# A change to a kernel

A Trainium2 kernel in raw Bass. Each change is traced through the code before it is run; then its result is given, and at the end why.

## The inputs

From the reference program:

~~~python
kernel_name = 'mk_adaln_d1_jaxref_r4_3610c8'
_drawn_inputs = setup_inputs
def setup_inputs(seed: int=0):
    np.random.seed(seed)
    _w = jnp.asarray
    def _L0_attn_setup():
        import jax, jax.numpy as jnp
        import numpy as np
        DIM = 256
        HEADS = 16
        HEAD_DIM = DIM // HEADS
        BLOCK = 32
        FEAT = 128
        EPS = 1e-08
        key = jax.random.key(seed)
        ks = jax.random.split(key, 5)
        b, n = (4, 1024)
        x = jax.random.normal(ks[0], (b, n, DIM), dtype=jnp.float32)
        Wqkv = jax.random.normal(ks[1], (DIM, 3 * DIM), dtype=jnp.float32) / np.sqrt(DIM)
        proj = jax.random.normal(ks[2], (HEADS, HEAD_DIM, FEAT), dtype=jnp.float32) / np.sqrt(HEAD_DIM)
        Wout = jax.random.normal(ks[3], (DIM, DIM), dtype=jnp.float32) / np.sqrt(DIM)
        bout = jnp.zeros((DIM,), dtype=jnp.float32)
        return {'x': x, 'Wqkv': Wqkv, 'proj': proj, 'Wout': Wout, 'bout': bout}
    _L0_attn_in = _L0_attn_setup()
    def _L0_ffn_setup():
        import jax, jax.numpy as jnp
        import numpy as np
        D_MODEL, FF_DIM = (256, 512)
        N_SHARED, N_ROUTED, TOP_K = (1, 8, 2)
        BATCH, SEQ = (2, 512)
        key = jax.random.key(seed)
        ks = jax.random.split(key, 8)
        init = lambda k, shape: jax.random.normal(k, shape, jnp.float32) * 0.02
        x = jax.random.normal(ks[0], (BATCH, SEQ, D_MODEL), jnp.float32)
        Wg = init(ks[1], (D_MODEL, N_ROUTED))
        Ws1 = init(ks[2], (D_MODEL, FF_DIM))
        Ws3 = init(ks[3], (D_MODEL, FF_DIM))
        Ws2 = init(ks[4], (FF_DIM, D_MODEL))
        We1 = init(ks[5], (N_ROUTED, D_MODEL, FF_DIM))
        We3 = init(ks[6], (N_ROUTED, D_MODEL, FF_DIM))
        We2 = init(ks[7], (N_ROUTED, FF_DIM, D_MODEL))
        return {'x': x, 'Wg': Wg, 'Ws1': Ws1, 'Ws3': Ws3, 'Ws2': Ws2, 'We1': We1, 'We3': We3, 'We2': We2}
    _L0_ffn_in = _L0_ffn_setup()
    _L0_c = _w((lambda *s: np.random.randn(*s).astype(np.float32) * 0.05)(8, 256))
    _L0_wmod = _w((lambda *s: np.random.randn(*s).astype(np.float32) * 0.05)(256, 6 * 256) * 256 ** (-0.5))
    _d = {'L0_attn_x': _L0_attn_in['x'], 'L0_attn_Wqkv': _L0_attn_in['Wqkv'], 'L0_attn_proj': _L0_attn_in['proj'], 'L0_attn_Wout': _L0_attn_in['Wout'], 'L0_attn_bout': _L0_attn_in['bout'], 'L0_ffn_Wg': _L0_ffn_in['Wg'], 'L0_ffn_Ws1': _L0_ffn_in['Ws1'], 'L0_ffn_Ws3': _L0_ffn_in['Ws3'], 'L0_ffn_Ws2': _L0_ffn_in['Ws2'], 'L0_ffn_We1': _L0_ffn_in['We1'], 'L0_ffn_We3': _L0_ffn_in['We3'], 'L0_ffn_We2': _L0_ffn_in['We2'], 'L0_c': _L0_c, 'L0_wmod': _L0_wmod}
    _x0 = _d['L0_attn_x']
    _d['L0_attn_x'] = jax.random.normal(jax.random.fold_in(jax.random.key(seed), 1), (8, 1024, 256), dtype=_x0.dtype)
    del _x0
    return _d
def setup_inputs(seed=0):
    import zlib
    import numpy as np
    out = dict(_drawn_inputs(seed))
    spreads = {'L0_attn_bout': (0.0, 0.332)}
    factors = {'L0_attn_proj': 8.0,
     'L0_ffn_Wg': 8.0,
     'L0_ffn_Ws1': 8.0,
     'L0_ffn_Ws3': 8.0,
     'L0_ffn_Ws2': 8.0,
     'L0_ffn_We1': 8.0,
     'L0_ffn_We3': 8.0,
     'L0_ffn_We2': 8.0}
    for name, (base, spread) in spreads.items():
        noise = np.random.default_rng([zlib.crc32(name.encode()), seed]).standard_normal(out[name].shape)
        drawn = base * np.exp(spread * noise) if base else spread * noise
        out[name] = jnp.asarray(drawn.astype(out[name].dtype))
    for name, factor in factors.items():
        out[name] = (out[name] * factor).astype(out[name].dtype)
    return out
~~~

## The kernel

This version passes the check below. Parts that the changes do not touch are left out, as marked.

~~~python
from contextlib import ExitStack
import concourse.bass as bass
from concourse import mybir
F32 = mybir.dt.float32
F16 = mybir.dt.float16
I32 = mybir.dt.int32
ALU = mybir.AluOpType
ACT = mybir.ActivationFunctionType
AX = mybir.AxisListType.X
P = 128
EPS_LN = 1e-5
EPS_Z = 1e-8
# ... lines 13 to 18 left out
def adaln_kernel(nc, x, wqkv, proj, wout, bout, wg, wexp, c, wmod, out):
    T, D = x.shape
    NBATCH = c.shape[0]
    H, DH, FEAT = proj.shape
    NE = wg.shape[1]
    GT = 512
    NT = GT // P
    G = T // GT
# ... lines 27 to 29 left out
    PAIRS = H // 2
# ... lines 31 to 35 left out
    GR = 256
    RT = GR // P
    FC = FF // P
    REGION = T + GR
    NG1 = 2 * T // GR + NE
    NG2 = T // GR
    DUMP = NE * REGION
    assert GT * 2 == T // NBATCH and G % 2 == 0 and NG1 % 2 == 0 and EW == 3072
    assert WCOLS == (NE + 1) * EW and WPIECE * 2 * G == WCOLS
    hx = nc.dram_tensor("h_by_expert", (DUMP + GR, 2 * D), F16).ap()
    hs = nc.dram_tensor("h_by_token", (T, 2 * D), F16).ap()
    x1d = nc.dram_tensor("x_after_attention", (T, D), F32).ap()
    yx = nc.dram_tensor("y_by_group", (NG1 * GR, D), F32).ap()
    modd = nc.dram_tensor("modulation_rows", (NBATCH, 5, D), F32).ap()
    ctx = ExitStack()
    with ctx:
        keep, phase = ExitStack(), ExitStack()
        ctx.enter_context(keep)
        def sb(name, shape, dt, stack=None):
            return (stack or phase).enter_context(nc.sbuf_tensor(name, shape, dt))
        def sem(name):
            return ctx.enter_context(nc.semaphore(name))
# ... lines 58 to 64 left out
        tab_e = sb("tab_e", [1, NG1], I32, keep)
        tab_r = sb("tab_r", [1, NG1], I32, keep)
# ... lines 67 to 72 left out
        xin = sb("xin", [P, NT, D], F32)
        hT = sb("hT", [P, KC, GT], F32)
        qk = sb("qk", [P, 4, 2, GT], F16)
        stk = sb("stk", [P, 2, PAIRS, GT], F16)
        v_sb = sb("v_sb", [P, 2, NT, H, VW], F32)
        feat = sb("feat", [P, 4, GT], F32)
        att = sb("att", [P, 2, GT], F32)
        o_sb = sb("o_sb", [P, H, NT, VW], F32)
        on = sb("on", [P, NT, D], F32)
        tT = sb("tT", [P, KC, GT], F32)
# ... lines 83 to 91 left out
        st6 = sb("st6", [P, 2, NT, 6], F32)
        mv = sb("mv", [P, 2, NT, 2], F32)
        rstd = sb("rstd", [P, 2, NT, 2], F32)
        vn = sb("vn", [P, 2, NT, 2], F32)
# ... lines 96 to 108 left out
        wmod_sb = stk[:, :, :, :].rearrange("p a b c -> p (a b c)").bitcast(F32)[:, 0:KC * 6 * D] \
# ... lines 110 to 118 left out
        pj = xin[0:DH, :, :].rearrange("p a b -> p (a b)")
        pj2 = x1[0:DH, :, :].rearrange("p a b -> p (a b)")
        halves = [hl[0:DH, :, :].rearrange("p a b -> p (a b)"),
                  feat[0:DH, :, :].rearrange("p a b -> p (a b)").bitcast(F16)[:, 0:2 * 8 * FEAT]]
        iota_i = row_all[:, 0:NE, :].rearrange("p a b -> p (a b)")
        tab = stk[:, :, :, :].rearrange("p a b c -> p (a b c)").bitcast(F32)
        phase.close()
        ph2 = ExitStack()
# ... lines 127 to 133 stand in the diff
        gy = sb("gy", [P, 2, RT, 2, D], F32, ph2)
        acc = sb("acc", [P, 2, RT, D], F32, ph2)
        x1b = sb("x1b", [P, 2, RT, D], F32, ph2)
        row_cur = sb("row_cur", [P, 2, RT * 2], I32, ph2)
        gb_sb = sb("gb_sb", [P, NBATCH, D], F32, ph2)
        rows_f = sb("rows_f", [P, 2, 2 * T // P], F32, ph2)
        ph2.close()
        ps = ctx.enter_context(nc.psum_tensor("ps", [P, 8, 512], F32))
        misc = ps[:, 7, :]
        feat_bank = lambda h, k: (6, 2)[h % 2] if k else h % 2
        names = [
            "consts_ready", "pst_cleared", "weights_in", "proj_hi", "proj_lo", "cT_psum", "cT_ready",
            "mod_psum", "mod_chain", "mod_rows", "modT_psum", "modT_ready", "stk_ones", "prep_stored",
            "x_loaded", "stats_chain", "moments1", "moments2", "pow1_done", "pow2_done", "rstd1_ready", "rstd2_ready", "xn_ready", "misc_filled", "misc_drained", "qk_hi",
# ... lines 148 to 157 left out
        S = {n: sem(n) for n in names}
        hrow_loaded = [S["hrow0_loaded"], S["hrow1_loaded"]]
        stack_loaded = [S["stack0_loaded"], S["stack1_loaded"]]
        def use(step, what):
            if isinstance(step, int):
# ... lines 163 to 179 left out
        def group_steps(eng, first, count, step):
            step(first, first // 2, 0, 0, True, False)
            with eng.Fori(0, (count - 2) // 2) as i:
                step(i * 2 + (1 + first), i + first // 2, i * 2 + 1, 1, False, False)
                step(i * 2 + (2 + first), i + (first // 2 + 1), i * 2 + 2, 0, False, False)
            step(first + count - 1, (first + count) // 2 - 1, count - 1, 1, False, True)
        def wait_apart(eng, s, value):
            if not isinstance(value, int):
# ... lines 188 to 201 left out
        def _(sp):
            for dst, src in ((wmod_sb, wmod.rearrange("(c p) n -> p c n", p=P)),
# ... lines 204 to 209 left out
                if len(dst.shape) == 2 and len(src.shape) == 3:
                    dst = dst.rearrange("d (h f) -> d h f", f=FEAT)
                sp.dma_start(dst, src).then_inc(S["weights_in"], 16)
            sp.wait_ge(S["pst_cleared"], 1)
            for half in range(2):
                sp.wait_ge(S["proj_lo"], half + 1)
                src = halves[half].rearrange("d (w h f) -> d w h f", w=2, f=FEAT)
                for hp in range(2):
                    for lane, w in ((0, 0), (2, 0), (4, 1)):
                        r = DH * (lane + hp)
                        sp.dma_start(pst[r:r + DH, half * 8 + hp:half * 8 + 8:2, :],
                                     src[:, w, hp:8:2, :]).then_inc(S["prep_stored"], 16)
            sp.wait_ge(S["mod_rows"], 1)
# ... lines 223 to 225 left out
            def load_weights(s, r):
                sp.dma_start(wst[:, :], wexp[:, bass.ds(s * (2 * WPIECE) + r * WPIECE, WPIECE)]) \
                    .then_inc(S["w_loaded"], 16)
            def load_stack(g, ch):
                wait_apart(sp, S["misc_drained"], use(g, f"F.k{ch}") + 1)
                for a in range(4):
                    for r, w in ((0, 0), (1, 1), (2, 0)):
                        sp.dma_start(stk[32 * r:32 * r + 32, :, 4 * ch + a, :],
                                     qk[32 * a:32 * a + 32, 2 * ch:2 * ch + 2, w, :]) \
                            .then_inc(stack_loaded[ch], 16)
            def back_loads(b, batch):
                sp.dma_start(x1[:, :, :], x[bass.ds(b * GT, GT), :].rearrange("(t p) d -> p t d", p=P)) \
                    .then_inc(S["xres_loaded"], 16)
                sp.dma_start(mod[:, :, :].rearrange("p r d -> p (r d)"),
                             modd[bass.ds(batch, 1), 0:4, :].rearrange("a r d -> a (r d)")
                             .to_broadcast([P, 4 * D])).then_inc(S["mod_loaded"], 16)
            def store_x1(b):
                wait_apart(sp, S["x1_ready"], 2 * b + 2)
                sp.dma_start(x1d[bass.ds(b * GT, GT), :].rearrange("(t p) d -> p t d", p=P), x1[:, :, :]) \
                    .then_inc(S["x1_stored"], 16)
            def store_hl(b):
                wait_apart(sp, S["hl_ready"], 2 * b + 3)
                sp.dma_start(hs[bass.ds(b * GT, GT), :].rearrange("(t p) d -> p t d", p=P), hl[:, :, :]) \
# ... lines 249 to 270 left out
            sp.wait_ge(S["stk_ones"], 1)
# ... lines 272 to 278 left out
            for e in range(NE):
                row = sp.value_load(tab_z[0:1, e:e + 1], min_val=0, max_val=DUMP - GR)
                sp.dma_start(hx[bass.ds(row, GR), :].rearrange("(t p) d -> p t d", p=P),
                             zeros[:, :].unsqueeze(1).to_broadcast([P, RT, 2 * D])).then_inc(S["zero_filled"], 16)
            sp.dma_start(hx[DUMP:DUMP + GR, :].rearrange("(t p) d -> p t d", p=P),
# ... lines 284 to 286 left out
            def load_rows(j, loc, par, first, routed):
                if not (routed and first):
                    wait_apart(sp, S["tr_filled"], j - 1)
                if routed:
                    row = sp.value_load(tab_r[0:1, bass.ds(loc, 1)], min_val=0, max_val=DUMP)
                    src = hx[bass.ds(row, GR), :]
                else:
                    src = hs[bass.ds(loc * GR, GR), :]
                sp.dma_start(hrow[:, par, :, :], src.rearrange("(t p) d -> p t d", p=P)) \
                    .then_inc(hrow_loaded[par], 16)
# ... lines 297 to 309 stand in the diff
            pool.memset(small[:, 5:6], 0.0).then_inc(S["hl_ready"], 1)
            pool.memset(ident[:, :], 0.0)
            pool.memset(ident16[:, :], 0.0)
            pool.memset(tri[:, :], 1.0)
            pool.memset(mask[:, :], 1.0)
            pool.memset(ones16[:, :], 1.0)
# ... lines 316 to 333 left out
            pool.affine_select(out=mv4, in_=mv4, compare_op=ALU.is_ge, fill=0.0, base=BLOCK - 1,
                               pattern=[[BLOCK, P // BLOCK], [0, BLOCK]], channel_multiplier=-1)
            pool.iota(iota_i[:, 0:NE], pattern=[[REGION, NE]], base=0, channel_multiplier=0)
            pool.iota(iota_i[:, NE:2 * NE], pattern=[[-1, NE]], base=NE, channel_multiplier=0)
            pool.iota(tab_r[0:1, :], pattern=[[1, NG1]], base=0, channel_multiplier=0) \
                .then_inc(S["consts_ready"], 1)
# ... lines 340 to 348 stand in the diff
                pool.tensor_tensor(rstd[:, which, t0:t1, 0], vn[:, which, t0:t1, 0], half_[:, t0:t1], ALU.pow) \
                    .then_inc(S[f"pow{k}_done"], 1)
# ... lines 351 to 356 stand in the diff
                pool.tensor_tensor(wlo[:, at], wst[:, :], whi[:, at], ALU.subtract).then_inc(S["w_lo"], 1)
            def residual_rows(b):
                pool.wait_ge(S["xres_loaded"], 16 * b + 16)
                pool.wait_ge(S["mod_loaded"], 16 * b + 16)
                pool.tensor_tensor(x1[:, :, :], x1[:, :, :], mod[:, 1:2, :].to_broadcast([P, NT, D]), ALU.add) \
                    .then_inc(S["xres_ready"], 1)
            def finish_rows(b):
                for hf in range(2):
                    inverse_std(1, 2 * hf, 2 * hf + 2, 2 * b + hf + 1)
                for hf in range(2):
                    rows = on[:, 2 * hf:2 * hf + 2, :]
                    pool.wait_ge(S["z_ready"], 2 * b + hf + 1)
                    pool.tensor_tensor(rows, rows, mod[:, 2:3, :].to_broadcast([P, 2, D]), ALU.mult) \
                        .then_inc(S["zmul_ready"], 1)
                    pool.wait_ge(S["zmul_ready"], 2 * b + hf + 1)
                    pool.tensor_tensor(rows, rows, mod[:, 3:4, :].to_broadcast([P, 2, D]), ALU.add) \
# ... lines 373 to 378 left out
            def scatter_rows(b):
                wait_apart(pool, S["rows_ready"], b + 1)
                wait_apart(pool, S["hl_ready"], 2 * b + 3)
                for t in range(NT):
                    for k in range(2):
                        pool.indirect_dma_start(
                            out=hx, out_offset=bass.IndirectOffsetOnAxis(ap=row_now[:, t, k:k + 1], axis=0),
                            in_=hl[:, t, :], in_offset=None).then_inc(S["scattered"], 16)
                wait_apart(pool, S["scattered"], 16 * 2 * NT * (b + 1))
            def step(g, par, back, front, *_):
                if front:
                    inverse_std(0, 0, NT, g + 2)
                if back:
                    residual_rows(g - 1)
                split_weights(g, 0)
                if back:
                    finish_rows(g - 1)
# ... lines 396 to 402 stand in the diff
            scatter_rows(G - 1)
            after_phase_a(pool)
            for n in range(2):
                pool.memset(small[:, 1:2], 0.0).then_inc(S["ysb_free"], 1)
                pool.wait_ge(S["ysb_free"], n + 1)
            def store_y(j, loc, par):
                pool.wait_ge(S["y_copied"], j + 1)
                pool.dma_start(yx[bass.ds(loc * GR, GR), :].rearrange("(t p) d -> p t d", p=P), ysb[:, par, :, :]) \
# ... lines 411 to 414 left out
            def routed(j, j2, loc, par, first, last):
                if not first:
                    store_y(j - 1, loc - 1, 1 - par)
                if last:
                    store_y(j, loc, par)
            group_steps(pool, 0, NG1, routed)
            pool.wait_ge(S["y_stored"], 16 * NG1)
            pool.wait_ge(S["rows_moved"], 1)
            def fetch(loc, par):
                pool.tensor_copy(row_cur[:, par, :],
                                 row_all[:, bass.ds(loc * RT, RT), :].rearrange("p t k -> p (t k)")) \
                    .then_inc(S["rowcur_ready"], 1)
                pool.dma_start(x1b[:, par, :, :], x1d[bass.ds(loc * GR, GR), :]
                               .rearrange("(t p) d -> p t d", p=P)).then_inc(S["x1b_loaded"], 16)
                wait_apart(pool, S["rowcur_ready"], loc + 1)
                for t in range(RT):
                    for k in range(2):
                        pool.indirect_dma_start(
                            out=gy[:, par, t, k, :], out_offset=None, in_=yx,
                            in_offset=bass.IndirectOffsetOnAxis(ap=row_cur[:, par, 2 * t + k:2 * t + k + 1], axis=0)
                        ).then_inc(S["gathered"], 16)
            def store_out(loc, par):
                pool.wait_ge(S["acc_ready"], loc + 1)
                pool.dma_start(out[bass.ds(loc * GR, GR), :].rearrange("(t p) d -> p t d", p=P), acc[:, par, :, :]) \
                    .then_inc(S["out_stored"], 16)
            def shared(j, j2, loc, par, first, last):
                if not first:
                    store_out(loc - 1, 1 - par)
                    pool.wait_ge(S["out_stored"], 16 * loc)
                if not last:
                    pool.wait_ge(S["gathered"], 64 * (loc + 1))
                    pool.wait_ge(S["x1b_loaded"], 16 * (loc + 1))
                    fetch(loc + 1, 1 - par)
                if last:
                    store_out(loc, par)
            fetch(0, 0)
            group_steps(pool, NG1, NG2, shared)
# ... lines 452 to 460 stand in the diff
            act.wait_ge(S["modT_psum"], 1)
            act.activation(modT[:, :, :, :].rearrange("p a b c -> p (a b c)"),
# ... lines 463 to 471 stand in the diff
                    ins = act.activation(xin[:, t, :], xin[:, t, :], ACT.Identity,
                                         scale=rstd[:, 0, t, 0:1], bias=rstd[:, 0, t, 1:2])
                ins.then_inc(S["xn_ready"], 1)
            def read_scratch(s, what):
                wait_apart(act, S["misc_filled"], use(s, what) + 1)
            def front_piece(s, what, batch, vpar):
                read_scratch(s, what)
                if what[:4] == "F.hT":
                    cc = int(what[4])
                    act.activation(hT[:, cc, :], misc, ACT.Identity,
                                   scale=modT[:, 1, cc, bass.ds(batch, 1)], bias=modT[:, 0, cc, bass.ds(batch, 1)]) \
                        .then_inc(S["misc_drained"], 1)
                elif what[:3] == "F.v":
                    tp = int(what[3])
                    act.activation(v_sb[:, vpar, 2 * tp:2 * tp + 2, :, 0:DH].rearrange("p t h d -> p (t h) d"),
                                   misc.rearrange("p (t d) -> p t d", d=DH), ACT.Copy) \
                        .then_inc(S["misc_drained"], 1)
                else:
                    jj = ["F.q0", "F.k0", "F.q1", "F.k1"].index(what)
                    if not (isinstance(s, int) and s < 0):
                        act.wait_ge(stack_loaded[jj // 2], 16 * 12 * (s + 1))
                    act.activation(qk[:, jj, 0, :], misc, ACT.Copy).then_inc(S["qk_hi"], 1)
            def back_piece(s, what):
                if what[:4] in ("B.oT", "B.nT"):
                    read_scratch(s, what)
                    act.activation(tT[:, int(what[4]), :], misc, ACT.Copy).then_inc(S["misc_drained"], 1)
# ... lines 498 to 507 left out
            def hi(b, hf):
                act.wait_ge(S["h2_ready"], 2 * b + hf + 1)
                act.activation(hl[:, 2 * hf:2 * hf + 2, 0:D], on[:, 2 * hf:2 * hf + 2, :], ACT.Copy) \
                    .then_inc(S["hi_ready"], 1)
            def exps(g, h):
                for k in range(2):
                    b = 2 * (h % 2) + k
                    act.wait_ge(S["feat_psum"], 32 * g + 2 * h + k + 1)
                    if k == 0 and not (isinstance(g, int) and g == 0 and h < 2):
                        act.wait_ge(S["scores_done"], 16 * g + h - 1)
                    act.activation(feat[:, b, :], ps[:, feat_bank(h, k), :], ACT.Exp, bias=small[:, 0:1]) \
                        .then_inc(S["exp_ready"], 1)
            def copy_o(g, pair):
                act.wait_ge(S["av_done"], 16 * g + 2 * pair + 2)
                act.activation(o_sb[:, 2 * pair:2 * pair + 2, :, :].rearrange("p h t v -> p (h t v)"),
                               ps[:, 5, 0:2 * NT * VW], ACT.Copy).then_inc(S["o_copied"], 1)
            def weights(g, r):
                act.wait_ge(S["w_loaded"], 32 * g + 16 * r + 16)
                act.activation(wst[:, :], wst[:, :], ACT.Copy, scale=WSCALE).then_inc(S["w_scaled"], 1)
                act.wait_ge(S["w_scaled"], 2 * g + r + 1)
                act.activation(whi[:, bass.ds(g * (2 * WPIECE) + r * WPIECE, WPIECE)], wst[:, :], ACT.Copy) \
                    .then_inc(S["w_hi"], 1)
            def step(g, par, back, front, batch_b, batch_f):
                if front:
                    load_x(g + 1)
                for h in range(H):
# ... lines 534 to 547 left out
                    for half in (0, 0.5):
                        for what, at in PLAN:
                            if at == h + half and what[0] == "F" and front:
                                front_piece(g, what, batch_f, 1 - par)
                            if at == h + half and what[0] == "B" and back:
                                back_piece(g, what)
                        if half == 0 and h % 2 == 0:
                            if h:
# ... lines 556 to 562 stand in the diff
            exps(0, 0)
            steps(act, step)
            copy_o(G - 1, PAIRS - 1)
            for what in ("B.oT0", "B.oT1"):
                back_piece(G, what)
            z(G - 1, 0)
            z(G - 1, 1)
            hi(G - 1, 0)
            hi(G - 1, 1)
            for what in ("B.nT0", "B.nT1", "B.route"):
                back_piece(G, what)
            after_phase_a(act)
            def hidden(j, par):
                for hf in range(2):
# ... lines 577 to 584 stand in the diff
                act.wait_ge(S["ysb_free"], j + 1)
                act.activation(ysb[:, par, :, :], ps[:, 4 + par, :].rearrange("p (t d) -> p t d", d=D),
                               ACT.Copy).then_inc(S["y_copied"], 1)
            def routed(j, j2, loc, par, first, last):
# ... lines 589 to 598 stand in the diff
        def _(dve):
            def chain(name, start=0):
                count = [start]
                def link(ins):
                    count[0] = count[0] + 1
                    ins.then_inc(S[name], 1)
                    wait_apart(dve, S[name], count[0])
                return link
            dve.wait_ge(S["weights_in"], 16 * 8)
            for half, src in enumerate((pj, pj2)):
# ... lines 609 to 614 stand in the diff
            link(dve.tensor_copy(m8[:, 0, :], mp[:, 0, :]))
            link(dve.tensor_scalar(m8[:, 1, :], mp[:, 1, :], 1.0, None, ALU.add))
            link(dve.tensor_scalar(rows8[:, 2, :], mp[:, 4, :], 1.0, HSCALE, ALU.add, ALU.mult))
            link(dve.tensor_scalar(rows8[:, 3, :], mp[:, 3, :], HSCALE, None, ALU.mult))
            for n, dst in ((2, rows8[:, 0, :]), (5, gb8)):
                link(dve.tensor_scalar(m8[:, 2, :], mp[:, n, :], 0.0, 2.0, ALU.is_ge, ALU.mult))
                link(dve.tensor_scalar(m8[:, 2, :], m8[:, 2, :], 1.0, None, ALU.subtract))
                link(dve.tensor_scalar(m8[:, 3, :], mp[:, n, :], -1.0, None, ALU.mult))
                link(dve.tensor_tensor(m8[:, 3, :], m8[:, 3, :], mp[:, n, :], ALU.max))
                link(dve.tensor_scalar(m8[:, 3, :], m8[:, 3, :], 0.25, None, ALU.max))
                link(dve.tensor_tensor(dst, m8[:, 2, :], m8[:, 3, :], ALU.mult))
# ... lines 626 to 647 stand in the diff
                dve.tensor_tensor(qk[:, jj, 1, :], misc, qk[:, jj, 0, :], ALU.subtract) \
                    .then_inc(S["misc_drained"], 1)
            def features(g, h, k):
                b = 2 * (h % 2) + k
                dve.wait_ge(S["exp_ready"], 32 * g + 2 * h + k + 1)
                dve.scalar_tensor_tensor(feat[:, b, :], feat[:, b, :], 1.0, ps[:, feat_bank(h, k), :], ALU.min, ALU.max) \
                    .then_inc(S["feat_ready"], 1)
            def mask_scores(g, h):
                dve.wait_ge(S["scores_done"], 16 * g + h + 1)
                if not (isinstance(g, int) and g == 0 and h < 2):
                    dve.wait_ge(S["av_done"], 16 * g + h - 1)
                dve.tensor_tensor(att[:, h % 2, :].rearrange("p (t q) -> p t q", t=NT),
                                  ps[:, 3 + h % 2, :].rearrange("p (t q) -> p t q", t=NT),
                                  mask[:, :].unsqueeze(1).to_broadcast([P, NT, P]), ALU.mult) \
                    .then_inc(S["att_ready"], 1)
            def normalise(b):
                dve.wait_ge(S["o_copied"], PAIRS * b + PAIRS)
                wait_apart(dve, S["hl_ready"], 2 * b + 1)
                link = chain("den_chain", 2 * b)
                den = rden[:, :].rearrange("p (h t) -> p h t", t=NT)
                link(dve.tensor_scalar(den, o_sb[:, :, :, DH], EPS_Z, None, ALU.add))
                link(dve.reciprocal(rden[:, :], rden[:, :]))
                for t in range(NT):
                    ins = dve.tensor_tensor(on[:, t, :].rearrange("p (h d) -> p h d", d=DH), o_sb[:, :, t, 0:DH],
                                            den[:, :, t].unsqueeze(2).to_broadcast([P, H, DH]), ALU.mult)
                ins.then_inc(S["on_ready"], 1)
            def residual(b, s, hf):
# ... lines 675 to 677 left out
                dve.tensor_tensor(xg, misc.rearrange("p (t d) -> p t d", d=D),
                                  mod[:, 0:1, :].to_broadcast([P, 2, D]), ALU.mult).then_inc(S["misc_drained"], 1)
                dve.wait_ge(S["misc_drained"], use(s, f"B.wo{hf}") + 1)
                rows = x1[:, 2 * hf:2 * hf + 2, :]
                dve.tensor_tensor(rows, rows, xg, ALU.add).then_inc(S["x1_ready"], 1)
            def stats2(b, hf):
                dve.wait_ge(S["x1_ready"], 2 * b + hf + 1)
                stats(x1, 1, range(2 * hf, 2 * hf + 2), chain("stats2_chain", 4 * b + 2 * hf))
            def route(b, s, part):
# ... lines 687 to 690 left out
                link = chain("route_chain", ROUTE * b + 2 * part)
# ... lines 692 to 695 left out
                if part == 0:
                    link(dve.tensor_scalar(gates, gates, 1.0, None, ALU.add))
# ... lines 698 to 701 left out
                elif part < 7 and step_of_k == 1:
                    link(dve.tensor_tensor(cmp_[:, :, :], cmp_[:, :, :], revb, ALU.mult))
                    signal(dve.tensor_reduce(key[:, k, :], cmp_[:, :, :], AX, ALU.max))
                elif part < 7:
                    link(dve.tensor_tensor(oh[:, k, :, :], revb, three(key[:, k, :]), ALU.is_equal))
                    if k == 0:
                        signal(dve.scalar_tensor_tensor(gates, oh[:, 0, :, :], -2.0, gates, ALU.mult, ALU.add))
                    else:
                        signal(dve.tensor_tensor(ohs[:, :, :], oh[:, 0, :, :], oh[:, 1, :, :], ALU.add))
                elif part == 7:
                    link(dve.tensor_tensor(wsum[:, :], top[:, 0, :], top[:, 1, :], ALU.add))
                    signal(dve.reciprocal(wsum[:, :], wsum[:, :]))
                else:
                    for k in range(2):
                        signal(dve.tensor_tensor(gate_w[:, bass.ds(b * NT, NT), k], top[:, k, :], wsum[:, :],
                                                 ALU.mult))
            def rank(b, s, par):
                dve.wait_ge(S["misc_filled"], use(s, "B.rank") + 1)
                link = chain("rank_chain", 5 * b)
                dve.tensor_tensor(pos[:, par, :, :], misc[:, 0:(NT + 1) * NE].rearrange("p (t e) -> p t e", e=NE),
                                  pos[:, 1 - par, NT:NT + 1, :].to_broadcast([P, NT + 1, NE]), ALU.add) \
                    .then_inc(S["misc_drained"], 1)
                dve.wait_ge(S["misc_drained"], use(s, "B.rank") + 1)
                for k in range(2):
                    link(dve.tensor_tensor(oh[:, k, :, :], oh[:, k, :, :], pos[:, par, 0:NT, :], ALU.mult))
                    link(dve.tensor_reduce(rowf[:, :, k], oh[:, k, :, :], AX, ALU.add))
                link(dve.tensor_copy(row_all[:, bass.ds(b * NT, NT), :], rowf[:, :, :]))
                dve.tensor_copy(row_now[:, :, :], rowf[:, :, :]).then_inc(S["rows_ready"], 1)
            def step(g, par, back, front, *_):
                for h in range(H):
# ... lines 732 to 739 left out
                    if front and h == 2:
                        front_stats(g + 1)
# ... lines 742 to 744 left out
                    if back:
                        if h == 1:
                            normalise(g - 1)
                        if h in (4, 5):
                            residual(g - 1, g, h - 4)
                            stats2(g - 1, h - 4)
                        if 12 <= h < 12 + PARTS // 3:
                            route(g - 1, g, 3 * (h - 12) + 2)
# ... lines 753 to 759 stand in the diff
                features(0, 0, k)
            steps(dve, step)
            b = G - 1
            normalise(b)
            for hf in range(2):
                residual(b, G, hf)
# ... lines 766 to 769 left out
            link = chain("table_chain")
            fin = pos[:, 1, NT, :]
            cols = lambda n: tab[0:1, n * NG1:(n + 1) * NG1]
            jj, ex, first_, row, off, ok = (cols(n) for n in range(6))
            big = tab[:, 8 * NG1:8 * NG1 + 4 * NE]
            start, ng, cum = (big[:, n * NE:(n + 1) * NE] for n in range(3))
            shift = small[:, 8:8 + NE]
            cube = tab[0:1, 16 * NG1:16 * NG1 + NG1 * NE].rearrange("p (j e) -> p j e", e=NE)
# ... lines 778 to 780 left out
            link(dve.tensor_scalar(start, rev[:, :], -float(REGION), float(REGION * NE), ALU.mult, ALU.add))
            link(dve.scalar_tensor_tensor(ng, fin, float(GR - 1), start, ALU.add, ALU.subtract))
            link(dve.tensor_copy(cnt_i[:, 0, :], ng))
            link(dve.tensor_scalar(cnt_i[:, 1, :], cnt_i[:, 0, :], GR.bit_length() - 1, None,
                                   ALU.arith_shift_right))
            link(dve.tensor_copy(ng, cnt_i[:, 1, :]))
            link(dve.tensor_scalar(shift, ng, float(GR), float(REGION), ALU.mult, ALU.subtract))
            start, ng, cum = start[0:1, :], ng[0:1, :], cum[0:1, :]
            link(dve.memset(start, 1.0))
            link(dve.tensor_tensor_scan(cum, start, ng, 0.0, ALU.mult, ALU.add))
            link(dve.tensor_tensor(cube, jj.unsqueeze(2).to_broadcast([1, NG1, NE]),
                                   cum.unsqueeze(1).to_broadcast([1, NG1, NE]), ALU.is_ge))
            link(dve.tensor_reduce(ex, cube, AX, ALU.add))
            link(dve.tensor_tensor(cube, cube, ng.unsqueeze(1).to_broadcast([1, NG1, NE]), ALU.mult))
            link(dve.tensor_reduce(first_, cube, AX, ALU.add))
            link(dve.tensor_scalar(ok, ex, NE - 0.5, None, ALU.is_le))
            link(dve.tensor_tensor(off, jj, first_, ALU.subtract))
            link(dve.tensor_scalar(off, off, float(GR), None, ALU.mult))
            link(dve.scalar_tensor_tensor(row, ex, float(REGION), off, ALU.mult, ALU.add))
            link(dve.tensor_scalar(off, row, float(DUMP), None, ALU.subtract))
            link(dve.tensor_tensor(off, off, ok, ALU.mult))
            link(dve.tensor_scalar(off, off, float(DUMP), None, ALU.add))
            link(dve.tensor_copy(tab_r[0:1, :], off))
            link(dve.tensor_scalar(ex, ex, float(NE - 1), None, ALU.min))
            link(dve.tensor_scalar(ex, ex, 1.0, float(EW), ALU.add, ALU.mult))
            dve.tensor_copy(tab_e[0:1, :], ex).then_inc(S["table_ready"], 1)
            after_phase_a(dve)
            def copy_hT(j, par):
                dve.wait_ge(S["tr_filled"], j + 1)
                dve.tensor_copy(hTr[:, par, :, :].rearrange("p c n -> p (c n)"), ps[:, 6, :].bitcast(F16)) \
                    .then_inc(S["hT_ready"], 1)
            def hidden(j, par, first, last):
                if not last:
# ... lines 814 to 828 stand in the diff
                dve.wait_ge(S["x1b_loaded"], 16 * loc + 16)
                link = chain("comb_chain", 3 * loc)
                w = lambda t, k: gate_w[:, bass.ds(loc * RT + t, 1), k]
                for t in range(RT):
                    ins = dve.scalar_tensor_tensor(acc[:, par, t, :], gy[:, par, t, 0, :], w(t, 0),
                                                   ps[:, 4 + par, t * D:(t + 1) * D], ALU.mult, ALU.add)
                link(ins)
                for t in range(RT):
                    ins = dve.scalar_tensor_tensor(acc[:, par, t, :], gy[:, par, t, 1, :], w(t, 1),
                                                   acc[:, par, t, :], ALU.mult, ALU.add)
                link(ins)
                link(dve.tensor_tensor(acc[:, par, :, :], acc[:, par, :, :],
                                       gb_sb[:, bass.ds(batch, 1), :].to_broadcast([P, RT, D]), ALU.mult))
                dve.tensor_tensor(acc[:, par, :, :], acc[:, par, :, :], x1b[:, par, :, :], ALU.add) \
                    .then_inc(S["acc_ready"], 1)
            PB = T // NBATCH // GR
            def shared(j, j2, loc, par, first, last):
                hidden(j, par, first, last)
                if not first:
                    combine(j - 1, loc - 1, 1 - par, (loc - 1) // PB)
                if last:
                    combine(j, loc, par, loc // PB)
            copy_hT(0, 0)
            link = chain("row_chain")
            rows_i = row_all[:, :, :].rearrange("p t k -> p (t k)")
            link(dve.tensor_copy(rows_f[:, 0, :], rows_i))
            for e in range(1, NE):
                link(dve.tensor_scalar(rows_f[:, 1, :], rows_i, float(e * REGION), None, ALU.is_ge))
                link(dve.scalar_tensor_tensor(rows_f[:, 0, :], rows_f[:, 1, :], shift[:, e - 1:e], rows_f[:, 0, :],
# ... lines 858 to 864 stand in the diff
        def _(pe):
            pe.wait_ge(S["consts_ready"], 4)
            pe.wait_ge(S["weights_in"], 16 * 8)
            for cc in range(KC):
                ins = pe.transpose(misc[:, cc * NBATCH:(cc + 1) * NBATCH], c_sb[:, cc * P:(cc + 1) * P],
                                   ident[0:NBATCH, 0:NBATCH])
            ins.then_inc(S["cT_psum"], 1)
            pe.wait_ge(S["cT_ready"], 1)
            for n in range(3):
                for cc in range(KC):
# ... lines 875 to 881 stand in the diff
                    ins = pe.transpose(misc[:, at:at + NBATCH], m8[:, r, cc * P:(cc + 1) * P],
                                       ident[0:NBATCH, 0:NBATCH])
            ins.then_inc(S["modT_psum"], 1)
            pe.wait_ge(S["modT_ready"], 1)
            def scratch(s, what):
                u = use(s, what)
                if not (isinstance(u, int) and u == 0):
                    pe.wait_ge(S["misc_drained"], u)
            def front_piece(s, what, vpar):
                scratch(s, what)
                if what[:4] == "F.hT":
                    cc = int(what[4])
                    pe.wait_ge(S["xn_ready"], s + 2)
                    for t in range(NT):
                        ins = pe.transpose(misc[:, t * P:(t + 1) * P], xin[:, t, cc * P:(cc + 1) * P], ident[:, :])
# ... lines 897 to 940 left out
            def features(g, h):
# ... lines 942 to 945 left out
                for k in range(2):
                    if k == 0 and not (isinstance(g, int) and g == 0 and h < 2):
                        pe.wait_ge(S["feat_ready"], 32 * g + 2 * h - 2)
                    if k == 1 and not (isinstance(g, int) and g == 0 and h < 2):
                        pe.wait_ge(S["feat_ready"], 32 * g + 2 * h - 1)
                    pe.matmul(ps[:, feat_bank(h, k), :], pst[:, h, :], stk[:, k, h // 2, :],
                              start=True, stop=True).then_inc(S["feat_psum"], 1)
            def scores(g, h):
                pe.wait_ge(S["feat_ready"], 32 * g + 2 * h + 2)
                if not (isinstance(g, int) and g == 0 and h < 2):
                    pe.wait_ge(S["att_ready"], 16 * g + h - 1)
                for t in range(NT):
                    tok = slice(t * P, (t + 1) * P)
                    ins = pe.matmul(ps[:, 3 + h % 2, tok], feat[:, 2 * (h % 2) + 1, tok],
                                    feat[:, 2 * (h % 2), tok], start=True, stop=True)
                ins.then_inc(S["scores_done"], 1)
            def weigh(g, h, par):
                pe.wait_ge(S["att_ready"], 16 * g + h + 1)
                pair = h // 2
                if h % 2 == 0 and not (isinstance(g, int) and g == 0 and pair < 1):
                    pe.wait_ge(S["o_copied"], PAIRS * g + pair)
                for t in range(NT):
                    at = (h % 2) * NT * VW + t * VW
                    ins = pe.matmul(ps[:, 5, at:at + VW], att[:, h % 2, t * P:(t + 1) * P], v_sb[:, par, t, h, :],
# ... lines 970 to 991 left out
            pe.wait_ge(S["stk_ones"], 1)
# ... lines 993 to 999 left out
            def turn(j, j2, par):
                pe.wait_ge(hrow_loaded[par], 16 * j2 + 16)
                if not (isinstance(j, int) and j == 0):
                    pe.wait_ge(S["hT_ready"], j)
                bank = ps[:, 6, :].bitcast(F16)
                for c4 in range(2 * KC):
                    for t in range(RT):
                        at = c4 * GR + t * P
                        ins = pe.transpose(bank[:, at:at + P], hrow[:, par, t, c4 * P:(c4 + 1) * P], ident16[:, :])
                ins.then_inc(S["tr_filled"], 1)
# ... lines 1010 to 1013 left out
            def up(j, par, col):
                pe.wait_ge(S["hT_ready"], j + 1)
                for hf in range(2):
                    if not (isinstance(j, int) and j == 0):
                        pe.wait_ge(S["g_ready"], 2 * j - 1 + hf)
                    for m in range(2):
                        for f in range(2):
                            def w(half, cc):
                                at = col + ((m * KC + cc) * FF + (2 * hf + f) * P)
                                return half[:, bass.ds(at, P)]
                            h = lambda lane, cc: hTr[:, par, lane * KC + cc, :]
                            ins = products(ps[:, 2 * hf + m, f * GR:(f + 1) * GR],
# ... lines 1026 to 1028 left out
            def down(j, par, col):
                pe.wait_ge(S["glo_ready"], 2 * j + 2)
                for t in range(RT):
                    g = lambda half, f: half[:, par, f, t * P:(t + 1) * P]
                    w = lambda half, f: half[:, bass.ds(col + (2 * KC * FF + f * D), D)]
                    ins = products(ps[:, 4 + par, t * D:(t + 1) * D],
                                   [q for f in range(FC) for q in
                                    ((g(ghi, f), w(whi, f)), (g(ghi, f), w(wlo, f)), (g(glo, f), w(whi, f)))])
                ins.then_inc(S["y_filled"], 1)
# ... lines 1038 to 1061 stand in the diff
    return w.reshape(n, chunk, w.shape[1]).transpose(1, 0, 2).reshape(chunk, -1)
def kernel(**inputs):
    import numpy as np
    import concourse.bacc as bacc
    from concourse.bass_utils import run_bass_kernel_spmd
    a = {k: np.asarray(v) for k, v in inputs.items()}
# ... lines 1068 to 1085 left out
~~~

## The check

Each version is built for the chip and then run in the instruction-level simulator with its race detector on. The run must end, and the outputs must be finite and agree with the reference within bounds. A version can fail by a data race, a semaphore race, a deadlock, NaN or inf, wrong values, a read of memory that it has not written, or a refusal by the build. The simulator fills memory that was never written with NaN and refuses most reads of bytes that still belong to an earlier tile. The race detector takes semaphore waits and drains, with what follows from them, as order. Queue order serves between TensorE's matmuls and transposes, except in the row-tile case below; on another engine it does not order a compute instruction's write after an earlier compute instruction's read, whatever the distance. It also counts as data races, when nothing orders them, two engines on one PSUM bank and 32-partition quadrant, reads included; two matmuls from different row tiles of one tiling mode into one bank and quadrant; and two Pool instructions in which different Q7 cores both read or both write the same 16 partitions, the cores being counted from each operand's start partition. A wait on an engine's compute instruction covers its earlier compute instructions. Most reads of SBUF or PSUM bytes last written under another tensor's name are refused, padding included.

## Change 1, to the kernel above

~~~diff
--- before.py
+++ after.py
@@ -127,7 +127,7 @@
         hrow = sb("hrow", [P, 2, RT, 2 * D], F16, ph2)
         hTr = sb("hTr", [P, 2, 2 * KC, GR], F16, ph2)
         sil = sb("sil", [P, 2, 2, GR], F32, ph2)
-        g32 = sb("g32", [P, 2, 2, GR], F32, ph2)
+        g32 = sb("g32", [P, 2, 2, 2, GR], F32, ph2)
         ghi = sb("ghi", [P, 2, FC, GR], F16, ph2)
         glo = sb("glo", [P, 2, FC, GR], F16, ph2)
         ysb = sb("ysb", [P, 2, RT, D], F32, ph2)
@@ -297,13 +297,14 @@
             def routed_loads(j, j2, loc, par, first, last):
                 if not last:
                     load_rows(j + 1, loc + 1, 1 - par, first, True)
+                else:
+                    load_rows(NG1, 0, 0, False, False)
             load_rows(0, 0, 0, True, True)
             sp.dma_start(gb_sb[:, :, :], modd[:, 4, :].partition_broadcast(P)).then_inc(S["gb_loaded"], 16)
             group_steps(sp, 0, NG1, routed_loads)
             def shared_loads(j, j2, loc, par, first, last):
                 if not last:
                     load_rows(j + 1, loc + 1, 1 - par, False, False)
-            load_rows(NG1, 0, 0, False, False)
             group_steps(sp, NG1, NG2, shared_loads)
         @block.gpsimd
         def _(pool):
@@ -340,9 +341,6 @@
             pool.wait_ge(S["consts_ready"], 3)
             pool.tensor_copy(pos[:, 1, NT, :], iota_i[:, 0:NE])
             pool.tensor_copy(rev[:, :], iota_i[:, NE:2 * NE]).then_inc(S["consts_ready"], 1)
-            pool.wait_ge(S["mod_psum"], 1)
-            pool.memset(stk[96:P, :, :, :], 1.0).then_inc(S["stk_ones"], 1)
-            pool.wait_ge(S["stk_ones"], 1)
             def inverse_std(which, t0, t1, n):
                 k = which + 1
                 pool.wait_ge(S[f"moments{k}"], n)
@@ -351,6 +349,11 @@
                 pool.wait_ge(S[f"pow{k}_done"], n)
                 pool.tensor_tensor(rstd[:, which, t0:t1, 1], rstd[:, which, t0:t1, 0], vn[:, which, t0:t1, 1],
                                    ALU.mult).then_inc(S[f"rstd{k}_ready"], 1)
+            inverse_std(0, 0, NT, 1)
+            pool.wait_ge(S["rstd1_ready"], 1)
+            pool.wait_ge(S["mod_psum"], 1)
+            pool.memset(stk[96:P, :, :, :], 1.0).then_inc(S["stk_ones"], 1)
+            pool.wait_ge(S["stk_ones"], 1)
             def split_weights(g, r):
                 pool.wait_ge(S["w_hi"], 2 * g + r + 1)
                 at = bass.ds(g * (2 * WPIECE) + r * WPIECE, WPIECE)
@@ -396,7 +399,6 @@
                 split_weights(g, 1)
                 if back:
                     scatter_rows(g - 1)
-            inverse_std(0, 0, NT, 1)
             steps(pool, step)
             residual_rows(G - 1)
             finish_rows(G - 1)
@@ -452,9 +454,14 @@
             pool.wait_ge(S["out_stored"], 16 * NG2)
         @block.scalar
         def _(act):
+            def load_x(f):
+                act.dma_start(xin[:, :, :], x[bass.ds(f * GT, GT), :].rearrange("(t p) d -> p t d", p=P)) \
+                    .then_inc(S["x_loaded"], 16)
             act.wait_ge(S["weights_in"], 16 * 8)
             for half, src in enumerate((pj, pj2)):
                 act.activation(halves[half][:, 0:8 * FEAT], src, ACT.Copy).then_inc(S["proj_hi"], 1)
+            act.wait_ge(S["proj_lo"], 1)
+            load_x(0)
             act.wait_ge(S["cT_psum"], 1)
             act.activation(cT, misc[:, 0:KC * NBATCH].rearrange("p (c b) -> p c b", c=KC), ACT.Silu) \
                 .then_inc(S["cT_ready"], 1)
@@ -463,9 +470,6 @@
                            misc[:, 0:2 * KC * NBATCH], ACT.Copy).then_inc(S["modT_ready"], 1)
             act.wait_ge(S["modT_ready"], 1)
             act.wait_ge(S["prep_stored"], 14 * 16)
-            def load_x(f):
-                act.dma_start(xin[:, :, :], x[bass.ds(f * GT, GT), :].rearrange("(t p) d -> p t d", p=P)) \
-                    .then_inc(S["x_loaded"], 16)
             def xn(f):
                 act.wait_ge(S["rstd1_ready"], f + 1)
                 for t in range(NT):
@@ -556,7 +560,6 @@
                                 copy_o(g, h // 2 - 1)
                             elif back:
                                 copy_o(g - 1, PAIRS - 1)
-            load_x(0)
             xn(0)
             for what in FRONT:
                 front_piece(-1, what, 0, 0)
@@ -577,8 +580,9 @@
                     act.wait_ge(S["ab_filled"], 2 * j + hf + 1)
                     act.activation(sil[:, hf, :, :], ps[:, 2 * hf, :].rearrange("p (c n) -> p c n", n=GR),
                                    ACT.Silu, scale=1.0 / (WSCALE * HSCALE)).then_inc(S["silu_ready"], 1)
+                for hf in range(2):
                     act.wait_ge(S["g_ready"], 2 * j + hf + 1)
-                    act.activation(ghi[:, par, 2 * hf:2 * hf + 2, :], g32[:, hf, :, :], ACT.Copy) \
+                    act.activation(ghi[:, par, 2 * hf:2 * hf + 2, :], g32[:, par, hf, :, :], ACT.Copy) \
                         .then_inc(S["ghi_ready"], 1)
             def copy_y(j, par):
                 act.wait_ge(S["y_filled"], j + 1)
@@ -589,10 +593,10 @@
                 hidden(j, par)
                 if not first:
                     copy_y(j - 1, 1 - par)
-                if last:
-                    copy_y(j, par)
             def shared(j, j2, loc, par, first, last):
                 hidden(j, par)
+                if first:
+                    copy_y(j - 1, 1 - par)
             group_steps(act, 0, NG1, routed)
             group_steps(act, NG1, NG2, shared)
         @block.vector
@@ -609,6 +613,23 @@
                 dve.wait_ge(S["proj_hi"], half + 1)
                 dve.tensor_tensor(halves[half][:, 8 * FEAT:16 * FEAT], src, halves[half][:, 0:8 * FEAT],
                                   ALU.subtract).then_inc(S["proj_lo"], 1)
+            def stats(src, which, tiles, link):
+                t0, t1 = tiles[0], tiles[-1] + 1
+                for t in tiles:
+                    ins = dve.bn_stats(st6[:, which, t, :], src[:, t, :])
+                link(ins)
+                for t in tiles:
+                    ins = dve.bn_aggr(mv[:, which, t, :], st6[:, which, t, :])
+                link(ins)
+                dve.tensor_scalar(vn[:, which, t0:t1, 0], mv[:, which, t0:t1, 1], EPS_LN, None, ALU.add)
+                ins = dve.tensor_scalar(vn[:, which, t0:t1, 1], mv[:, which, t0:t1, 0], -1.0, None, ALU.mult)
+                ins.then_inc(S[("moments1", "moments2")[which]], 1)
+            def front_stats(f):
+                dve.wait_ge(S["x_loaded"], 16 * f + 16)
+                if not (isinstance(f, int) and f == 0):
+                    dve.wait_ge(S["xn_ready"], f)
+                stats(xin, 0, range(NT), chain("stats_chain", 2 * f))
+            front_stats(0)
             dve.wait_ge(S["mod_psum"], 1)
             mp = ps[0:NBATCH, 0:3, :].rearrange("p a (b n) -> p (a b) n", n=D)
             link = chain("mod_chain")
@@ -626,22 +647,6 @@
             link(dve.tensor_tensor(rows8[:, 1, :], rows8[:, 0, :], bout8, ALU.mult))
             dve.tensor_scalar(gb8, gb8, 1.0 / (3.0 * GSCALE * WSCALE), None, ALU.mult) \
                 .then_inc(S["mod_rows"], 1)
-            def stats(src, which, tiles, link):
-                t0, t1 = tiles[0], tiles[-1] + 1
-                for t in tiles:
-                    ins = dve.bn_stats(st6[:, which, t, :], src[:, t, :])
-                link(ins)
-                for t in tiles:
-                    ins = dve.bn_aggr(mv[:, which, t, :], st6[:, which, t, :])
-                link(ins)
-                dve.tensor_scalar(vn[:, which, t0:t1, 0], mv[:, which, t0:t1, 1], EPS_LN, None, ALU.add)
-                ins = dve.tensor_scalar(vn[:, which, t0:t1, 1], mv[:, which, t0:t1, 0], -1.0, None, ALU.mult)
-                ins.then_inc(S[("moments1", "moments2")[which]], 1)
-            def front_stats(f):
-                dve.wait_ge(S["x_loaded"], 16 * f + 16)
-                if not (isinstance(f, int) and f == 0):
-                    dve.wait_ge(S["xn_ready"], f)
-                stats(xin, 0, range(NT), chain("stats_chain", 2 * f))
             def lo(s, what):
                 jj = ["F.q0", "F.k0", "F.q1", "F.k1"].index(what)
                 dve.wait_ge(S["qk_hi"], 4 * (s + 1) + jj + 1)
@@ -753,7 +758,6 @@
                         if h == 15:
                             rank(g - 1, g, 1 - par)
             dve.wait_ge(S["modT_psum"], 1)
-            front_stats(0)
             for what in ("F.q0", "F.k0", "F.q1", "F.k1"):
                 lo(-1, what)
             for k in range(2):
@@ -814,15 +818,16 @@
                     copy_hT(j + 1, 1 - par)
                 for hf in range(2):
                     dve.wait_ge(S["silu_ready"], 2 * j + hf + 1)
-                    dve.scalar_tensor_tensor(g32[:, hf, :, :].rearrange("p c n -> p (c n)"), ps[:, 2 * hf + 1, :],
+                    dve.scalar_tensor_tensor(g32[:, par, hf, :, :].rearrange("p c n -> p (c n)"), ps[:, 2 * hf + 1, :],
                                              GSCALE / (WSCALE * HSCALE),
                                              sil[:, hf, :, :].rearrange("p c n -> p (c n)"), ALU.mult, ALU.mult) \
                         .then_inc(S["g_ready"], 1)
+                for hf in range(2):
                     dve.wait_ge(S["ghi_ready"], 2 * j + hf + 1)
-                    dve.tensor_tensor(glo[:, par, 2 * hf:2 * hf + 2, :], g32[:, hf, :, :],
+                    dve.tensor_tensor(glo[:, par, 2 * hf:2 * hf + 2, :], g32[:, par, hf, :, :],
                                       ghi[:, par, 2 * hf:2 * hf + 2, :], ALU.subtract).then_inc(S["glo_ready"], 1)
             def routed(j, j2, loc, par, first, last):
-                hidden(j, par, first, last)
+                hidden(j, par, first, False)
             def combine(j, loc, par, batch):
                 dve.wait_ge(S["y_filled"], j + 1)
                 dve.wait_ge(S["gathered"], 64 * loc + 64)
@@ -858,7 +863,6 @@
                                               ALU.mult, ALU.add))
             dve.tensor_copy(rows_i, rows_f[:, 0, :]).then_inc(S["rows_moved"], 1)
             group_steps(dve, 0, NG1, routed)
-            copy_hT(NG1, 0)
             dve.wait_ge(S["gb_loaded"], 16)
             group_steps(dve, NG1, NG2, shared)
         @block.tensor
@@ -875,7 +879,7 @@
                     ins = pe.matmul(ps[0:NBATCH, n, :], cT[:, cc, :], wmod_sb[:, cc, n * 512:(n + 1) * 512],
                                     start=(cc == 0), stop=(cc == KC - 1))
             ins.then_inc(S["mod_psum"], 1)
-            pe.wait_ge(S["mod_rows"], 1)
+            pe.wait_ge(S["mod_chain"], 2)
             for r in range(2):
                 for cc in range(KC):
                     at = (r * KC + cc) * NBATCH
@@ -1038,24 +1042,19 @@
             def column(loc):
                 return pe.value_load(tab_e[0:1, bass.ds(loc, 1)], min_val=EW, max_val=NE * EW)
             def routed(j, j2, loc, par, first, last):
-                if not last:
-                    turn(j + 1, j2 + par, 1 - par)
+                turn(j + 1, j2 + par, 1 - par)
                 up(j, par, column(loc))
                 if not first:
                     down(j - 1, 1 - par, column(loc - 1))
-                if last:
-                    down(j, par, column(loc))
             def shared(j, j2, loc, par, first, last):
                 if not last:
                     turn(j + 1, j2 + par, 1 - par)
                 up(j, par, 0)
-                if not first:
-                    down(j - 1, 1 - par, 0)
+                down(j - 1, 1 - par, column(NG1 - 1) if first else 0)
                 if last:
                     down(j, par, 0)
             turn(0, 0, 0)
             group_steps(pe, 0, NG1, routed)
-            turn(NG1, NG1 // 2, 0)
             group_steps(pe, NG1, NG2, shared)
 def _by_partition(w, chunk=128):
     n = w.shape[0] // chunk
~~~

### Trace

1. Hunks in order.
- `g32` gains a leading parity dimension, 4 KiB to 8 KiB per partition.
- SP: `load_rows(NG1, 0, 0, False, False)` moves into the last `routed_loads`; touches `hrow[:, 0]`, `hrow0_loaded`, `tr_filled`.
- Pool: `inverse_std(0, 0, NT, 1)` moves ahead of the `stk[96:P]` memset; touches `moments1`, `pow1_done`, `rstd1_ready`, `stk_ones`.
- Act: `load_x(0)` moves up behind a new `proj_lo` wait; writes `xin`.
- Act: `hidden` becomes two loops, silu then `ghi`; `copy_y(71)` moves into the first `shared`.
- DVE: `front_stats(0)` moves ahead of the `mod_psum` wait; touches `xin`, `st6`, `mv`, `vn`.
- DVE: `hidden` becomes two loops with `g32[:, par, hf]`; `copy_hT(NG1, 0)` moves into the last `routed`.
- PE: `mod_rows` becomes `mod_chain` >= 2; `turn(NG1)` moves into the last `routed`, and `down(71)` into the first `shared`.

2. `g32` space. The second-phase tensors printed come to roughly 58 KiB per partition after growth (`gy`, `gb_sb` and `g32` at 8 KiB each, most others 4 KiB). They are entered after `phase.close()`, over first-phase tensors of which the printed ones already exceed that (`stk` alone is 16 KiB). Growth is small and under the phase peak. Access `g32[:, par, hf, :, :]` gives [P, 2, 256], matching `ghi[:, par, 2*hf:2*hf+2, :]`; the flattened form is 512 wide, matching one PSUM bank.

3. Early load of `xin`. `pj` is `xin[0:DH]`. Who still reads it? Act's half-0 copy increments `proj_hi`; DVE waits `proj_hi` >= 1, subtracts, and increments `proj_lo`. Act's `act.wait_ge(S["proj_lo"], 1)` therefore covers both reads, and `weights_in` 128 covers the DMA that filled `pj`. The second half uses `pj2` in `x1` and is untouched. Whether another setup alias (`m8`, `rows8`, `bout8`) lies in `xin` stands in the left-out lines 96 to 118; nothing printed puts one there.

4. Front statistics. DVE has issued both `proj_lo` increments, then waits `x_loaded` >= 16. Act needs only `proj_lo` 1 to issue that load. `stats` links twice on `stats_chain` (1, 2) and increments `moments1`. Pool waits `moments1` >= 1, then `pow1_done`, then `rstd1_ready` 1. Could this hold Pool against something DVE or Act needs first? PE needs `consts_ready` 4, incremented before; the prep stores need `pst_cleared`, whose increment is in left-out lines, while the printed Pool code after this point never makes it. `stk_ones` comes later, but SP waits for it only after the prep stores, and PE only after `modT_ready`. No cycle. The memset still follows `mod_psum`, after PE's last read of `wmod_sb`.

5. Act's in-place `xn(0)` waits `rstd1_ready` 1. That follows Pool, which follows `moments1`, which follows DVE's reads of `xin`. The write is ordered behind load and reads alike.

6. PE at `mod_chain` >= 2. Link 1 writes `m8[:, 0]`, link 2 writes `m8[:, 1]`. The transposes read `m8[:, r]` for r in 0, 1 only. Later links write `m8[:, 2]`, `m8[:, 3]`, `rows8` and `gb8`. Only DVE increments this semaphore, each time after waiting for the previous count, so no other increment can stand in. The transposes write bank 7; DVE is reading banks 0 to 2. Act's earlier bank-7 read was closed by `cT_ready`.

7. Did the dropped `mod_rows` wait also guard banks 0 to 2 from PE's first `features`? Those use banks 0 and 6. PE's front work waits `xn_ready`; Act reaches `xn(0)` only after `prep_stored` 14*16. Twelve of those are the printed proj stores; the other two follow SP's `mod_rows` wait. Hence DVE's `mp` reads precede PE's feature writes. Independently, features need `stack_loaded`, which needs DVE's `lo` pieces, queued after the chain. Closed.

8. Split `hidden` loops, trip j. Act writes `sil[hf]` at j: DVE read it at j-1, and Act waited `g_ready` 2(j-1)+2 in its second loop. DVE writes `g32[par]` at j: Act's read at j-2 was closed by DVE's own `ghi_ready` waits. DVE's own `glo` read at j-2 precedes the `g_ready` increments of j-1, which Act awaits before the silu(j) that DVE awaits, so a semaphore path orders this same-engine pair too. PE `up(j)` overwrites banks 0, 1 after `g_ready` 2j-1 and banks 2, 3 after 2j, past both readers. Does DVE's second multiply stall without `ghi`? It needs only `silu_ready` 2j+2, which Act now issues before any `ghi`. No cycle.

9. `ghi[par]` and `glo[par]` at j against PE `down(j-2)`: PE runs `down(j-2)` in trip j-1, before `up(j)`. `ab_filled` of j therefore covers it for Act, and for DVE through `silu_ready`. DVE's read of `ghi` at j-2 precedes `g_ready` of j-1.

10. Boundary loads, NG1 = 72. Last routed trip: j=71, j2=35, par=1. `turn(72, 36, 0)` waits `hrow0_loaded` >= 592. Even groups 0 to 70 give 36 loads, plus the moved one, 37*16 = 592. SP issues it after `tr_filled` 71, so turn 70, the last reader of slot 0, is done; turn 71 runs in PE's trip 70. `turn(72)` also waits `hT_ready` 72, and copy 71 is in DVE's trip 70. DVE trip 71 passes `last=False`, so it runs `copy_hT(72, 0)` on `tr_filled` 73, which PE supplies at the start of its trip 71. Slot 0 of `hTr` was last read by `up(70)`, earlier on PE.

11. Boundary outputs. PE shared trip 72: turn 73, `up(72)`, then `down(71, 1, column(71))`, bank 5, `glo_ready` 144 from DVE trip 71. The column is the expert's, not 0. Act trip 72: `hidden(72)`, then `copy_y(71, 1)` on `y_filled` 72 and `ysb_free` 72. Pool's last trip stores 71 on `y_copied` 72, then waits `y_stored` 16*72.

12. Could DVE block that? `combine(72)` waits `gathered` 64 in trip 73, after `hidden(73)`; Act's `copy_y(71)` needs only `hidden(72)`, PE's trip 72 and `ysb_free` 72. No cycle. Bank 5 is next written by `down(73)`, which waits `glo_ready` of 73, after Act's `ghi` of 73, which is behind `copy_y(71)` on Act. Bank 4 in `down(72)` is likewise behind `copy_y(70)`. The Trainium skill says TensorE matmuls complete in program order, so `y_filled` still stands for whole trips.

13. Weighing. No printed access lacks an order and every count is reached. The riskiest new access is the early `xin` load, closed for `pj` by `proj_lo` >= 1; the unseen alias lines leave a small residue for a race. The forecast is a pass.

Verdict before the run: it passes the check (chance of passing: 85 in 100).

### Result

The version passed the check.

## Why change 1 passed

A near version failed with a data race:

~~~text
RaceCondition: Serialization hazard (Pool instruction with Q7 core 6 writing SBUF partitions 96-111 then Pool instruction with Q7 core 0 writing SBUF partitions 96-111): the earlier instruction is Pool instruction #29 and engine Pool is only synchronized with Pool instructions through #28 when the current instruction issues; two Q7 cores both reading, or both writing, the same 16 SBUF partitions at the same time can corrupt data and hang the Pool engine (seen on trn2 hardware). Make the Pool engine wait for the earlier instruction's completion before it issues the current one.
Earlier instruction:
[cut]
~~~

From that version to this one:

~~~diff
--- before.py
+++ after.py
@@ -351,4 +351,5 @@
                                    ALU.mult).then_inc(S[f"rstd{k}_ready"], 1)
             inverse_std(0, 0, NT, 1)
+            pool.wait_ge(S["rstd1_ready"], 1)
             pool.wait_ge(S["mod_psum"], 1)
             pool.memset(stk[96:P, :, :, :], 1.0).then_inc(S["stk_ones"], 1)
~~~

The riskiest place is the moved `inverse_std(0, 0, NT, 1)` on Pool. It now stands directly before `pool.memset(stk[96:P, :, :, :], 1.0)`. Its last instruction writes `rstd` from partition 0, so Q7 core 6 writes partitions 96-111. The memset starts at partition 96, so its core 0 writes those same partitions. The message states the deciding rule: two Pool instructions in which different cores write the same 16 partitions need a completion wait between them. The GPSIMD skill page adds that consecutive Pool instructions are no barrier between cores.

The added `pool.wait_ge(S["rstd1_ready"], 1)` supplies that wait, because the last multiply of `inverse_std` increments `rstd1_ready`. The near version lacks only this line. Its message says the earlier instruction is core 6 writing 96-111, with Pool synchronised only through #28 when the core 0 write issues; #29 is likely that multiply and the later one the memset. The neighbouring `pool.wait_ge(S["mod_psum"], 1)` waits for PE and does not cover it.

After the memset, `pool.wait_ge(S["stk_ones"], 1)` still separates it from the next Pool work. Before the change, the memset followed the `consts_ready` copies and `inverse_std` came after that `stk_ones` wait, so the pair stood in the other order and was separated.

On a chip. No chip run of this version is shown, and a pass in the simulator leaves that open.

The trace in hindsight. The forecast was right, but the trace never reached the place where the change most easily breaks. Step 4 handles the Pool move as a deadlock question and orders the memset only against PE's reads of `wmod_sb`; it mentions `rstd1_ready` 1 without testing which Q7 cores write which partitions on either side of the memset. Step 13's "The riskiest new access is the early `xin` load" is false: the near version broke at the memset after `inverse_std`. Recounted, 37*16 = 592, `tr_filled` 73 and `glo_ready` 144 hold. Steps 3 and 4 leaned on left-out lines, the setup aliases and the `pst_cleared` increment; the pass settles both doubts for the simulator's check.

To carry over. When a Pool instruction is moved next to another whose operand starts at a different partition, count the Q7 cores from each start partition and look for a completion wait between the two.
